# A change to a kernel

A Trainium2 kernel in raw Bass for eight cores. Each change is traced through the code before it is run; then its result is given, and at the end why.

## The inputs

From the reference program:

~~~python
kernel_name = 'mk_adaln_d1_jaxref_r4_85a4fd'
_drawn_inputs = setup_inputs
def setup_inputs(seed: int=0):
    np.random.seed(seed)
    _w = jnp.asarray
    def _L0_attn_setup():
        import jax, jax.numpy as jnp
        import numpy as np
        B, SQ, H = (2, 512, 512)
        NH = 16
        HN = H // NH
        key = jax.random.key(seed)
        ks = jax.random.split(key, 6)
        query = jax.random.normal(ks[0], (B, SQ, H), dtype=jnp.float32)
        k_in = jax.random.normal(ks[1], (B, SQ, H), dtype=jnp.float32)
        v_in = jax.random.normal(ks[2], (B, SQ, H), dtype=jnp.float32)
        Wqkv = jax.random.normal(ks[3], (3 * H, H), dtype=jnp.float32) * (1.0 / np.sqrt(H))
        Wproj = jax.random.normal(ks[4], (H, H), dtype=jnp.float32) * (1.0 / np.sqrt(H))
        bproj = jnp.zeros((H,), dtype=jnp.float32)
        return {'query': query, 'key': k_in, 'value': v_in, 'Wqkv': Wqkv, 'Wproj': Wproj, 'bproj': bproj}
    _L0_attn_in = _L0_attn_setup()
    def _L0_ffn_setup():
        import jax, jax.numpy as jnp
        import numpy as np
        DIM = 512
        HID = 1408
        ZERO_POINT = 128.0
        def _qlinear(x, wq, scale):
            W = (wq.astype(jnp.float32) - ZERO_POINT) * scale[:, None]
            return jnp.einsum('bsd,hd->bsh', x, W)
        key = jax.random.key(seed)
        ks = jax.random.split(key, 7)
        B, S = (4, 512)
        sg = jax.random.uniform(ks[1], (HID,)) * (0.02 / np.sqrt(DIM)) + 0.0001
        su = jax.random.uniform(ks[3], (HID,)) * (0.02 / np.sqrt(DIM)) + 0.0001
        sd = jax.random.uniform(ks[5], (DIM,)) * (0.02 / np.sqrt(HID)) + 0.0001
        return {'x': jax.random.normal(ks[0], (B, S, DIM), dtype=jnp.float32), 'wq_gate': jax.random.randint(ks[2], (HID, DIM), 0, 64, dtype=jnp.int32), 's_gate': sg, 'wq_up': jax.random.randint(ks[4], (HID, DIM), 0, 64, dtype=jnp.int32), 's_up': su, 'wq_down': jax.random.randint(ks[6], (DIM, HID), 0, 64, dtype=jnp.int32), 's_down': sd}
    _L0_ffn_in = _L0_ffn_setup()
    _L0_c = _w((lambda *s: np.random.randn(*s).astype(np.float32) * 0.05)(2, 512))
    _L0_wmod = _w((lambda *s: np.random.randn(*s).astype(np.float32) * 0.05)(512, 6 * 512) * 512 ** (-0.5))
    _d = {'L0_attn_query': _L0_attn_in['query'], 'L0_attn_key': _L0_attn_in['key'], 'L0_attn_value': _L0_attn_in['value'], 'L0_attn_Wqkv': _L0_attn_in['Wqkv'], 'L0_attn_Wproj': _L0_attn_in['Wproj'], 'L0_attn_bproj': _L0_attn_in['bproj'], 'L0_ffn_wq_gate': _L0_ffn_in['wq_gate'], 'L0_ffn_s_gate': _L0_ffn_in['s_gate'], 'L0_ffn_wq_up': _L0_ffn_in['wq_up'], 'L0_ffn_s_up': _L0_ffn_in['s_up'], 'L0_ffn_wq_down': _L0_ffn_in['wq_down'], 'L0_ffn_s_down': _L0_ffn_in['s_down'], 'L0_c': _L0_c, 'L0_wmod': _L0_wmod}
    _x0 = _d['L0_attn_query']
    _d['L0_attn_query'] = jax.random.normal(jax.random.fold_in(jax.random.key(seed), 1), (2, 1024, 512), dtype=_x0.dtype)
    del _x0
    return _d
def setup_inputs(seed=0):
    import zlib
    import numpy as np
    out = dict(_drawn_inputs(seed))
    spreads = {'L0_attn_bproj': (0.0, 0.334)}
    factors = {'L0_attn_Wqkv': 3.369,
     'L0_attn_Wproj': 3.366,
     'L0_ffn_s_gate': 8.0,
     'L0_ffn_s_up': 8.0,
     'L0_ffn_s_down': 8.0}
    for name, (base, spread) in spreads.items():
        noise = np.random.default_rng([zlib.crc32(name.encode()), seed]).standard_normal(out[name].shape)
        drawn = base * np.exp(spread * noise) if base else spread * noise
        out[name] = jnp.asarray(drawn.astype(out[name].dtype))
    for name, factor in factors.items():
        out[name] = (out[name] * factor).astype(out[name].dtype)
    return out
~~~

## The kernel

This version passes the check below. Parts that the changes do not touch are left out, as marked.

~~~python
import numpy as np
import concourse.bass as bass
import concourse.mybir as mybir
from concourse.bass_utils import run_bass_kernel_spmd
FP32 = mybir.dt.float32
FP32R = mybir.dt.float32r
INT32 = mybir.dt.int32
ALU = mybir.AluOpType
ACT = mybir.ActivationFunctionType
AX = mybir.AxisListType
CORES = 8
P = 128
B, SEQ, D = 2, 1024, 512
NTOK = B * SEQ
NH, HD = 16, 32
QUARTERS = CORES // B
OWN = SEQ // QUARTERS
OT = OWN // P
KT = D // P
CH_HEADS = NH // B
HG = P // HD
NHG = CH_HEADS // HG
NG = B * NHG
KV = CH_HEADS * HD
HID = 1408
HT = HID // P
BANK = 512
CH = BANK
NCH = NTOK // CH
CT = CH // P
NKT = SEQ // P
NMOD = 6
CA, SA, GA, GB, CB, SB = range(NMOD)
MOD_COLUMNS = (1, 0, 2, 5, 4, 3)
EPS = 1e-5
GATE_FLOOR = 0.25
ZERO_POINT = 128.0
EXACT_R = 2048.0
NORM = float(np.float32(1.0) / np.sqrt(np.float32(HD)))
USES = [("P", 0, CA), ("S", 0, CA), ("P", 0, SA), ("S", 0, SA), ("K", 0, 0), ("K", 0, 1), ("Q", 0, 0), ("V", 0, 0), ("V", 0, 1),
        ("K", 1, 0), ("K", 1, 1), ("V", 1, 0), ("P", 1, GA), ("V", 1, 1), ("P", 1, GB),
        ("K", 2, 0), ("K", 2, 1), ("Q", 2, 0), ("V", 2, 0), ("V", 2, 1), ("S", 2, GA), ("S", 2, GB),
        ("K", 3, 0), ("K", 3, 1), ("V", 3, 0), ("P", 3, CB), ("V", 3, 1), ("P", 3, SB)]
USE_AT = {use: n for n, use in enumerate(USES)}
STAGED = [use for use in USES if use[0] in "KQ"]
K_ROWS, Q_ROWS = (0, 0, 1), (0, 1, 0)
STACK = len(K_ROWS) * HD
ROUNDS = HG * OT * 2
UNITS = NG * NKT
PAIRS = UNITS // 2
PSLOTS = 4
PROJ_AT = {3 * NKT: 0, 3 * NKT + 2: 1}
LOW_ORDER = (2, 0, 3, 1)
CLOCK_STEPS = 6
PIECES = 8
PIECES_IN = {u: 1 for u in range(UNITS - 3 * PIECES, UNITS)}
assert sum(PIECES_IN.values()) == 3 * PIECES
ROUND_ORDER = [(g, h, qt, half) for b in range(B) for half in range(2)
               for g in range(b * NHG, (b + 1) * NHG) for h in range(HG) for qt in range(OT)]
FIRST_ROUND = {ch: ch * NHG * HG * OT for ch in range(NCH)}
LAST_ROUND = {g: max(n for n, r in enumerate(ROUND_ORDER) if r[0] == g) for g in range(NG)}
ROUNDS_IN = {("V", 1, 0): 5, ("P", 1, GA): 1, ("V", 1, 1): 5, ("P", 1, GB): 1, ("K", 2, 0): 2, ("K", 2, 1): 2,
             ("Q", 2, 0): 3, ("V", 2, 0): 5, ("V", 2, 1): 5, ("S", 2, GA): 1, ("S", 2, GB): 1, ("K", 3, 0): 1,
             ("K", 3, 1): 2, ("V", 3, 0): 6, ("P", 3, CB): 1, ("V", 3, 1): 6, ("P", 3, SB): 1}
TURN_X = (("V", 0, 0), ("V", 1, 0), ("K", 2, 1))
SECOND_SPLIT = (("V", 0, 0), ("V", 1, 0), ("Q", 2, 0))
VECTOR_SPLIT = 3
STATS_AT = (None, ("Q", 0, 0), ("K", 1, 1))
NORM_AT = (("K", 0, 1), ("K", 1, 0), ("V", 1, 1))
FIRST_TURN = ("K", 3, 0)
TURN_AT = NKT - 2
WP_HI_AT = (1, 2, 3, 4)
WP_LO_AT = (3, 3, 4, 5)
STEP_ROUNDS = (2, 2, 2, 2, 2, 2, 0, 0) + (2, 2, 0, 0, 0, 0, 0, 0)
assert sum(ROUNDS_IN.values()) + sum(STEP_ROUNDS) == NG * ROUNDS
def build(nc, x, cT, wmod, wq, wk, wv, wproj, bproj, wg, sg, wu, su, wd, sd, out):
    base = (nc.sbuf_base + 31) // 32 * 32
    mark = [base]
    def place(name, shape, dtype, at=None):
        size = 4 * int(np.prod(shape[1:]))
        where = mark[0] if at is None else at
        t = nc.alloc_sbuf_tensor_at(name, shape, dtype, offset=where)
        if at is None:
            mark[0] = where + (size + 31) // 32 * 32
        return t, where
    ident, _ = place("ident", [P, P], FP32)
    ones, _ = place("ones", [P, HD], FP32)
    quarter, _ = place("quarter", [P, HD], FP32)
    own_row, _ = place("own_row", [P, P], FP32)
    cond_in, _ = place("cond_in", [P, KT, B], FP32)
    cond, _ = place("cond", [P, KT, HD], FP32)
    partial, _ = place("partial", [P, 2, D], FP32)
    modcol, _ = place("modcol", [P, NMOD, KT, B], FP32)
    sg_col, _ = place("sg_col", [P, HT], FP32)
    su_col, _ = place("su_col", [P, HT], FP32)
    stats, _ = place("stats", [P, CT, 6], FP32)
    meanvar, _ = place("meanvar", [P, CT, 2], FP32)
    var_eps, _ = place("var_eps", [P, CT], FP32)
    rstd, _ = place("rstd", [P, CT], FP32)
    minus_half, _ = place("minus_half", [P, CT], FP32)
    half_max, _ = place("half_max", [P, NG, HG, OT, 2], FP32)
    nmax, _ = place("nmax", [P, 2, HG, OT], FP32)
    wmax, _ = place("wmax", [P, 3, PIECES], FP32)
    wmax1, _ = place("wmax1", [P, 1], FP32)
    wmax_row, _ = place("wmax_row", [1, P], FP32)
    wmax_all, _ = place("wmax_all", [1, 1], FP32)
    wide, _ = place("wide", [1, 1], INT32)
    k_stack, q_stack, at_kst, at_qst = [], [], [], []
    for b in range(B):
        t, at = place(f"k_stack{b}", [P, NHG, HG, SEQ], FP32R)
        k_stack.append(t), at_kst.append(at)
        t, at = place(f"q_stack{b}", [P, NHG, HG, OWN], FP32R)
        q_stack.append(t), at_qst.append(at)
    v, at_v = place("v", [P, NTOK // P, KV], FP32)
    wmod_sb, at_wmod = place("wmod_sb", [P, 2, KT, D], FP32)
    probs, _ = place("probs", [P, PSLOTS, HG, OWN], FP32, at=at_wmod)
    early = mark[0]
    xin, _ = place("xin", [P, 2, CT, D], FP32)
    hT_hi, _ = place("hT_hi", [P, 2, KT, CH], FP32R)
    hT_lo, at_lo = place("hT_lo", [P, 2, KT, CH], FP32R)
    hT_full, _ = place("hT_full", [P, 2, KT, CH], FP32, at=at_lo)
    w_hi, _ = place("w_hi", [P, 3, KT, KV], FP32R)
    w_lo, _ = place("w_lo", [P, 3, KT, KV], FP32R)
    gates, at_gates = place("gates", [P, 2, D], FP32)
    w_raw, at_wraw = place("w_raw", [P, 3, KT, KV], FP32)
    stage, _ = place("stage", [P, 2, 2, CH], FP32R, at=at_wraw)
    q_stage, _ = place("q_stage", [P, 2, CH], FP32R, at=at_wraw + 8 * KT * KV)
    gate_raw, _ = place("gate_raw", [P, 2, D], FP32, at=at_wraw + 8 * KT * KV)
    early_end = mark[0]
    assert early_end <= nc.sbuf_usable_end, (early_end, nc.sbuf_usable_end)
    mark[0] = early
    wp_raw, _ = place("wp_raw", [P, NG, D], FP32)
    wp_lo, _ = place("wp_lo", [P, NG, D], FP32R, at=early)
    wp_hi, _ = place("wp_hi", [P, NG, D], FP32R)
    assert 4 * NG * D <= 4 * CT * D
    ffn_at = []
    for j in range(2):
        ffn_at.append(place(f"ffn_raw{j}", [P, HT * D], INT32)[1])
    ffn_at.append(at_kst[0])
    ctx, _ = place("ctx", [P, OWN], FP32)
    rden, _ = place("rden", [P, OWN], FP32)
    ctx_hi, _ = place("ctx_hi", [P, 2, OWN], FP32R)
    ctx_lo, _ = place("ctx_lo", [P, 2, OWN], FP32R)
    bproj_bc, _ = place("bproj_bc", [P, D], FP32)
    sd_bc, _ = place("sd_bc", [P, D], FP32)
    assert mark[0] <= at_gates
    psum2, _ = place("psum2", [P, 2, HG, OWN], FP32, at=at_wraw)
    assert 2 * HG * OWN <= 2 * KT * KV
    ffn_raw = [place(f"ffn_int{j}", [P, HT * D], INT32, at=ffn_at[j])[0] for j in range(3)]
    ffn_w = [place(f"ffn_w{j}", [P, HT * D], FP32, at=ffn_at[j])[0] for j in range(3)]
    ffn_w_r = [place(f"ffn_w_r{j}", [P, HT * D], FP32R, at=ffn_at[j])[0] for j in range(3)]
    x1, _ = place("x1", [P, OT, D], FP32, at=at_kst[0] + 4 * HT * D)
    assert HT * D + OT * D <= NHG * HG * SEQ
    hs, _ = place("hs", [P, 2, HT, OWN], FP32R, at=at_kst[1])
    xs, _ = place("xs", [P, 2, KT, OWN], FP32R, at=at_kst[1] + 8 * HT * OWN)
    assert 2 * (HT + KT) * OWN <= NHG * HG * SEQ
    gsil, _ = place("gsil", [P, 2, OWN], FP32, at=at_v)
    gated, _ = place("gated", [P, 2, OWN], FP32, at=at_v + 8 * OWN)
    x2full, _ = place("x2full", [P, KT, OWN], FP32, at=at_v + 16 * OWN)
    xn2, _ = place("xn2", [P, OT, D], FP32, at=at_wmod)
    yy, _ = place("yy", [P, OT, D], FP32, at=at_wmod + 4 * OT * D)
    S = nc.alloc_psum_tensor("S", [P, HG, BANK], FP32)
    M = nc.alloc_psum_tensor("M", [P, 2, BANK], FP32)
    A = nc.alloc_psum_tensor("A", [P, 2, BANK], FP32)
    def sem(name):
        return nc.alloc_semaphore(name)
    c_loaded, small_loaded, own_loaded, wp_loaded, rows_loaded, stored = (sem(n) for n in (
        "c_loaded", "small_loaded", "own_loaded", "wp_loaded", "rows_loaded", "stored"))
# ... lines 169 to 172 left out
    wmod_loaded = [sem(f"wmod_loaded{i}") for i in range(2)]
    ffn_loaded = [sem(f"ffn_loaded{j}") for j in range(3)]
    consts_ready, selectors_ready, pool_chain, dve_chain, cond_ready = (sem(n) for n in (
        "consts_ready", "selectors_ready", "pool_chain", "dve_chain", "cond_ready"))
# ... lines 177 to 181 left out
    ones_ready, max_ready, max_done, nmax_ready, m_turned, mrow_ready = (sem(n) for n in (
        "ones_ready", "max_ready", "max_done", "nmax_ready", "m_turned", "mrow_ready"))
    scores_ready, exp_done, pair_done, pv_done, den_done = (sem(n) for n in (
        "scores_ready", "exp_done", "pair_done", "pv_done", "den_done"))
    rden_ready, ctx_ready, ctx_hi_ready, ctx_lo_ready = (sem(n) for n in (
        "rden_ready", "ctx_ready", "ctx_hi_ready", "ctx_lo_ready"))
    wp_gated, wp_hi_ready, wp_lo_ready, proj_ready, gates_sized, gates_ready, residual_ready = (sem(n) for n in (
        "wp_gated", "wp_hi_ready", "wp_lo_ready", "proj_ready", "gates_sized", "gates_ready", "residual_ready"))
    conv_ready, wide_conv_ready, rows_scaled = sem("conv_ready"), sem("wide_conv_ready"), sem("rows_scaled")
    wmax_ready, wmax_reduced, wmax_spread, wide_ready = (sem(n) for n in (
        "wmax_ready", "wmax_reduced", "wmax_spread", "wide_ready"))
    x1_ready, var2_ready, rstd2_ready, xn2_ready, x2T_ready, x2_hi, x2_full, x2_lo, x2_hi_late, x2_full_late, x2_lo_late = (sem(n) for n in (
        "x1_ready", "var2_ready", "rstd2_ready", "xn2_ready", "x2T_ready", "x2_hi", "x2_full", "x2_lo", "x2_hi_late", "x2_full_late", "x2_lo_late"))
    gate_done, up_done, silu_done, gated_ready, h_hi, h_lo, h_lo_last, down_done, y_scaled = (sem(n) for n in (
        "gate_done", "up_done", "silu_done", "gated_ready", "h_hi", "h_lo", "h_lo_last", "down_done", "y_scaled"))
    y_ready = [sem(f"y_ready{tt}") for tt in range(OT)]
    def wait(eng, semaphore, value):
        if value > 0:
            eng.wait_ge(semaphore, value)
    KINDS = ("K", "Q", "V")
    COPIED = 16 * len(K_ROWS) * HG
    def staging(use):
        kind, _, i = use
        return q_stage if kind == "Q" else stage[:, i, :, :]
    def restack_keys(eng, ch, rows):
        wait_evacuated(eng, ("K", ch, NHG - 1))
        at = ch % (NCH // B) * CH
        for row in rows:
            for h in range(HG):
                to = k_stack[ch // (NCH // B)][HD * row:HD * (row + 1), :, h, at:at + CH]
                of = stage[HD * h:HD * (h + 1), :, K_ROWS[row], :]
                eng.dma_start(to.bitcast(FP32), of.bitcast(FP32)).then_inc(k_restacked[ch], 16)
    def restack_queries(eng, b, rows):
        wait_evacuated(eng, ("Q", b * (NCH // B), 0))
        for row in rows:
            for h in range(HG):
                to = q_stack[b][HD * row:HD * (row + 1), :, h, :]
                of = q_stage[HD * h:HD * (h + 1), Q_ROWS[row], :].rearrange("d (g t) -> d g t", g=NHG)
                eng.dma_start(to.bitcast(FP32), of.bitcast(FP32)).then_inc(q_restacked[b], 16)
    def rounds_in(use):
        first = sum(ROUNDS_IN.get(u, 0) for u in USES[:USE_AT[use]])
        return range(first, first + ROUNDS_IN.get(use, 0))
    TURNED = rounds_in(FIRST_TURN).stop
    assert LAST_ROUND[0] < TURNED
    def rounds_of(u):
        first = sum(ROUNDS_IN.values()) + sum(STEP_ROUNDS[:u])
        return range(first, first + sum(STEP_ROUNDS[u:u + 1]))
    def sums_to(j):
        return sum(not direct(before) for before in range(j + 1))
    def direct(j):
        return 2 * j % NKT == NKT - 2
    def pieces_of(u):
        first = sum(PIECES_IN.get(before, 0) for before in range(u))
        return range(first, first + PIECES_IN.get(u, 0))
    def uses_of(ch):
        return [use for use in USES if use[1] == ch]
    def wait_evacuated(eng, use):
        n = USE_AT[use]
        eng.wait_ge(bank_free[n % 2], n // 2 + 1)
    def by_width(eng, program, wide_weights, weights):
        eng.wait_ge(wide_ready, 1)
        is_wide = eng.value_load(wide[0:1, 0:1])
        with eng.If(is_wide == 0):
            program(weights)
        with eng.Else():
            program(wide_weights)
    def if_wide(eng, program):
        eng.wait_ge(wide_ready, 1)
        is_wide = eng.value_load(wide[0:1, 0:1])
        with eng.If(is_wide != 0):
            program()
    columns_done, columns_ready = sem("columns_done"), sem("columns_ready")
    def gate_bank(ht):
        return A[:, 0, 0:OWN] if ht == 0 else S[:, ht % 2, 0:OWN]
    def up_bank(ht):
        return A[:, 1, 0:OWN] if ht == 0 else S[:, 2 + ht % 2, 0:OWN]
    block = nc.Block()
    block.__enter__()
    @block.sync
    def _(sp):
        def load_x(ch):
            wait(sp, xT_ready, (ch - 1) * KT)
            sp.dma_start(xin[:, ch % 2, :, :], x[ch]).then_inc(x_loaded[ch % 2], 16)
        def load_mod(n):
            wait(sp, use_done, USE_AT[next(use for use in USES if use[0] == "P" and use[2] == n - 2)] + 1 if n >= 2 else 0)
            sp.dma_start(wmod_sb[:, n % 2, :, :], wmod[n]).then_inc(wmod_loaded[n % 2], 16)
        def load_w(part):
            sp.dma_start(w_raw[:, part, :, :], (wk, wq, wv)[part]).then_inc(w_loaded[part], 16)
        sp.dma_start(cond_in[:, :, :], cT).then_inc(c_loaded, 16)
        load_x(0)
        load_mod(CA)
        load_mod(SA)
        load_w(KINDS.index("K"))
        load_x(1)
        load_w(KINDS.index("Q"))
        load_w(KINDS.index("V"))
        load_mod(GA)
        load_mod(GB)
        load_x(2)
        restack_keys(sp, 0, range(2))
        restack_queries(sp, 0, range(2))
        load_x(3)
        restack_keys(sp, 1, range(2))
        load_mod(CB)
        load_mod(SB)
        restack_keys(sp, 2, range(2))
        restack_queries(sp, 1, range(2))
        sp.wait_ge(xT_ready, 3 * KT)
        sp.dma_start(wp_raw[:, :, :], wproj).then_inc(wp_loaded, 16)
        restack_keys(sp, 3, range(2))
        sp.wait_ge(use_done, len(USES))
        sp.dma_start(ffn_raw[0][:, :], wg).then_inc(ffn_loaded[0], 16)
        sp.dma_start(ffn_raw[1][:, :], wu).then_inc(ffn_loaded[1], 16)
        sp.dma_start(bproj_bc[:, :], bproj.rearrange("(o n) -> o n", o=1).broadcast_to([P, D])).then_inc(rows_loaded, 16)
        sp.dma_start(sd_bc[:, :], sd.rearrange("(o n) -> o n", o=1).broadcast_to([P, D])).then_inc(rows_loaded, 16)
        sp.wait_ge(scores_ready, NHG * NKT)
        sp.dma_start(x1[:, :, :], x[0][:, 0:OT, :]).then_inc(own_loaded, 16)
        sp.dma_start(ffn_raw[2][:, :], wd).then_inc(ffn_loaded[2], 16)
        def reload_weights():
            sp.wait_ge(conv_ready, 3 * PIECES)
            for j, w in enumerate((wg, wu, wd)):
                sp.dma_start(ffn_raw[j][:, :], w).then_inc(ffn_loaded[j], 16)
        if_wide(sp, reload_weights)
        for tt in range(OT):
            sp.wait_ge(y_ready[tt], 1)
            sp.dma_start(out[tt * P:(tt + 1) * P, :], yy[:, tt, :]).then_inc(stored, 16)
        sp.wait_ge(stored, 16 * OT)
    @block.tensor
    def _(pe):
        def mod_partial(n, bank):
            for kt in range(KT):
                rows = slice(HD * kt, HD * (kt + 1))
                mm = pe.matmul(bank[rows, :], cond[:, kt, :], wmod_sb[:, n % 2, kt, :], start=True, stop=True, tile_position=(0, HD * kt))
            return mm
        def mod_sum(n, bank):
            if n in (GA, GB):
                return pe.matmul(bank, own_row[:, :], partial[:, n % 2, :], start=True, stop=True)
            for jt in range(KT):
                mm = pe.matmul(bank[:, jt * B:(jt + 1) * B], partial[:, n % 2, jt * P:(jt + 1) * P], quarter[:, 0:B], start=True, stop=True)
            return mm
        def turn_x(ch, tiles):
            pe.wait_ge(xn_ready, ch + 1)
            for kt in tiles:
                wait(pe, hT_full_ready, (ch - 1) * KT + kt + 1)
                if ch > VECTOR_SPLIT:
                    pe.wait_ge(hT_hi_ready, (ch - 1) * KT + kt + 1)
                for i in range(CT):
                    mm = pe.transpose(S[:, kt, i * P:(i + 1) * P], xin[:, ch % 2, i, kt * P:(kt + 1) * P], ident[:, :])
                mm.then_inc(xT_ready, 1)
        def three(target, left, right, kt, first, last):
            (left_hi, left_lo), (right_hi, right_lo) = left, right
            pe.matmul(target, left_lo, right_hi, start=first, stop=False)
            pe.matmul(target, left_hi, right_lo, start=False, stop=False)
            return pe.matmul(target, left_hi, right_hi, start=False, stop=last)
        def keys_high(n, tiles, rounds):
            _, ch, i = USES[n]
            for kt in tiles:
                pe.wait_ge(hT_hi_ready, ch * KT + kt + 1)
                for w in (w_hi, w_lo):
                    pe.matmul(A[:, n % 2, :], w[:, 0, kt, i * P:(i + 1) * P], hT_hi[:, ch % 2, kt, :], start=(kt == 0 and w is w_hi), stop=False)
                key_rounds(rounds, kt)
        def key_rounds(rounds, step):
            for left in rounds[step * len(rounds) // (2 * KT):(step + 1) * len(rounds) // (2 * KT)]:
                max_scores(left)
        def keys_low(n, rounds):
            _, ch, i = USES[n]
            for kt in range(KT):
                pe.wait_ge(hT_lo_ready, ch * KT + kt + 1)
                mm = pe.matmul(A[:, n % 2, :], w_hi[:, 0, kt, i * P:(i + 1) * P], hT_lo[:, ch % 2, kt, :], start=False, stop=(kt == KT - 1))
                if kt == KT - 1:
                    mm.then_inc(use_done, 1)
                key_rounds(rounds, KT + kt)
        def project(n):
            rounds = list(rounds_in(USES[n]))
            kind, ch, i = USES[n]
            bank, slot = A[:, n % 2, :], ch % 2
            wait(pe, bank_free[n % 2], n // 2)
            if kind == "P":
                pe.wait_ge(wmod_loaded[i % 2], 16 * (i // 2 + 1))
                mm = mod_partial(i, bank)
            elif kind == "S":
                wait_evacuated(pe, next(use for use in USES if use[0] == "P" and use[2] == i))
                mm = mod_sum(i, bank)
            else:
                part = KINDS.index(kind)
                if ch == 0:
                    pe.wait_ge(w_hi_ready[part], 1)
                    pe.wait_ge(w_lo_ready[part], 1)
                if kind == "K":
                    keys_high(n, range(KT // 2 if USES[n] == ("K", 0, 1) else 0, KT), rounds)
                    if USES[n] == ("K", 0, 0):
                        wait(pe, bank_free[(n + 1) % 2], (n + 1) // 2)
                        keys_high(n + 1, range(KT // 2), rounds)
                    keys_low(n, rounds)
                    return
                for tile in range(2):
                    for kt in range(KT):
                        if kind == "V":
                            at = (2 * i + tile) * P
                            left = [h[:, slot, kt, at:at + P] for h in (hT_hi, hT_lo)]
                            right = [w[:, part, kt, :] for w in (w_hi, w_lo)]
                            target = bank[:, tile * KV:(tile + 1) * KV]
                        else:
                            left = [w[:, part, kt, tile * P:(tile + 1) * P] for w in (w_hi, w_lo)]
                            right = [h[:, slot, kt, 0:OWN] for h in (hT_hi, hT_lo)]
                            target = bank[:, tile * OWN:(tile + 1) * OWN]
                        mm = three(target, left, right, kt, kt == 0, kt == KT - 1)
                        if tile == 1 and kt == KT - 1:
                            mm.then_inc(use_done, 1)
                        step = tile * KT + kt
                        for left in rounds[step * len(rounds) // (2 * KT):(step + 1) * len(rounds) // (2 * KT)]:
                            max_scores(left)
                return
            mm.then_inc(use_done, 1)
            for left in rounds:
                max_scores(left)
        def max_scores(n):
            g, h, qt, half = ROUND_ORDER[n]
# ... lines 400 to 408 left out
            pe.matmul(M[:, n % 2, :], q_stack[b][0:STACK, hg, h, qt * P:(qt + 1) * P],
                      k_stack[b][0:STACK, hg, h, half * BANK:(half + 1) * BANK], start=True, stop=True).then_inc(max_ready, 1)
        def turn_m(g, rounds):
            pe.wait_ge(nmax_ready, g + 1)
            pe.wait_ge(max_done, rounds)
            wait(pe, mrow_ready, g)
            for r in range(HG * OT):
                h, qt = r // OT, r % OT
                mm = pe.transpose(M[0:1, r // 4, r % 4 * P:(r % 4 + 1) * P], nmax[:, g % 2, h, qt:qt + 1], ident[:, :])
            mm.then_inc(m_turned, 1)
        def scores(u):
            g, kt = u // NKT, u % NKT
            b, hg = g // NHG, g % NHG
            if kt == 0:
                pe.wait_ge(mrow_ready, g + 1)
                pe.wait_ge(ones_ready, g + 1)
            wait(pe, exp_done, u - 1)
            for h in range(HG):
                mm = pe.matmul(S[:, u % 2 * 2 + h // 2, h % 2 * OWN:(h % 2 + 1) * OWN], k_stack[b][0:STACK + 1, hg, h, kt * P:(kt + 1) * P],
                               q_stack[b][0:STACK + 1, hg, h, :], start=True, stop=True)
            mm.then_inc(scores_ready, 1)
        def pv(u):
            g, kt = u // NKT, u % NKT
            b, hg = g // NHG, g % NHG
            pe.wait_ge(exp_done, u + 1)
            if kt == 0:
                wait(pe, ctx_ready, (g - 1) * OT)
            for h in range(HG):
                at = (hg * HG + h) * HD
                mm = pe.matmul(A[HD * h:HD * (h + 1), g % 2, 0:OWN], v[:, b * NKT + kt, at:at + HD], probs[:, u % PSLOTS, h, :],
                               start=(kt == 0), stop=(kt == NKT - 1), tile_position=(0, HD * h), skip_group_check=True)
            mm.then_inc(pv_done, 1)
        def den(j, tiles=range(2)):
# ... lines 442 to 448 left out
            for t, term in enumerate(terms):
                for h in range(HG):
                    mm = pe.matmul(A[HD * h:HD * (h + 1), g % 2, OWN:2 * OWN], ones[:, :], term[:, h, :],
                                   start=False, stop=(last and t == len(terms) - 1), tile_position=(0, HD * h), skip_group_check=True)
            if tiles[-1] == 1:
                mm.then_inc(den_done, 1)
        def proj(g):
            if g == 0:
                pe.wait_ge(wp_lo_ready, NG)
                pe.wait_ge(mrow_ready, NG)
            for tt in range(OT):
                pe.wait_ge(ctx_lo_ready, g * OT + tt + 1)
                tokens = slice(tt * P, (tt + 1) * P)
                three(M[:, tt, :], [c[:, g % 2, tokens] for c in (ctx_hi, ctx_lo)], [w[:, g, :] for w in (wp_hi, wp_lo)],
                      g, g == 0, g == NG - 1).then_inc(proj_ready, 1)
        def keep_clock(steps, bank):
            for _ in range(steps):
                pe.matmul(bank, ident[:, :], ident[:, :], start=True, stop=True)
        pe.wait_ge(consts_ready, 1)
        keep_clock(28, M[:, 0, 0:P])
# ... lines 469 to 522 left out
        for at, n in enumerate((CB, SB)):
# ... lines 524 to 530 left out
        def ffn(weights):
            def typed(a):
                return a if weights is ffn_w_r else a.bitcast(FP32)
            if weights is ffn_w:
                pe.wait_ge(wide_conv_ready, 3)
# ... lines 536 to 538 left out
            def gate_up(ht, w, bank):
                for h in range(2):
                    for kt in range(KT):
                        mm = pe.matmul(bank, w[:, kt, ht * P:(ht + 1) * P], typed(xs[:, h, kt, :]),
                                       start=(h + kt == 0), stop=(h * kt == KT - 1))
                return mm
            def down(ht, tt, parts=range(2)):
                for h in parts:
                    if ht < HT - 1:
                        pe.wait_ge((h_hi, h_lo)[h], ht + 1)
                    else:
                        pe.wait_ge((h_hi, h_lo_last)[h], (HT, 1)[h])
                    mm = pe.matmul(M[:, tt, :], typed(hs[:, h, ht, tt * P:(tt + 1) * P]), down_w[:, ht, :],
                                   start=(h + ht == 0), stop=(h * ht == HT - 1))
                return mm
# ... lines 554 to 584 left out
        pe.wait_ge(columns_ready, 2)
        by_width(pe, ffn, ffn_w, ffn_w_r)
    @block.scalar
    def _(act):
# ... lines 589 to 593 left out
        def high_w(part):
            act.wait_ge(w_loaded[part], 16)
            nc.scalar.activation(w_hi[:, part, :, :], w_raw[:, part, :, :], ACT.Copy).then_inc(w_hi_ready[part], 1)
# ... lines 597 to 633 left out
        def copy_m(g):
            act.wait_ge(m_turned, g + 1)
            nc.scalar.activation(q_stack[g // NHG][STACK:STACK + 1, g % NHG, :, :].rearrange("p h t -> p (h t)"),
                                 M[0:1, :, :].rearrange("p h t -> p (h t)"), ACT.Copy).then_inc(mrow_ready, 1)
        def convert_weights(n):
            j, piece = n // PIECES, n % PIECES
            at = slice(piece * HT * D // PIECES, (piece + 1) * HT * D // PIECES)
            act.wait_ge(wmax_ready, n + 1)
            nc.scalar.activation(ffn_w_r[j][:, at], ffn_raw[j][:, at], ACT.Copy, bias=-ZERO_POINT).then_inc(conv_ready, 1)
        def high_ctx(g):
            for half in range(OT):
                at = slice(half * P, (half + 1) * P)
                act.wait_ge(ctx_ready, g * OT + half + 1)
                wait(act, proj_ready, (g - 1) * OT)
                nc.scalar.activation(ctx_hi[:, g % 2, at], ctx[:, at], ACT.Copy).then_inc(ctx_hi_ready, 1)
# ... lines 649 to 654 left out
        for ch in range(NCH):
            for use in uses_of(ch)[4 if ch == 0 else 0:]:
# ... lines 657 to 667 left out
                if behind[0] == "Q":
                    restack_queries(act, ch // (NCH // B), range(2, 3))
        for u in range(UNITS):
            g, kt = u // NKT, u % NKT
# ... lines 672 to 704 left out
        for ht in range(HT + 1):
            if ht < HT:
                act.wait_ge(gate_done, ht + 1)
                wait(act, gated_ready, ht - 1)
                nc.scalar.activation(gsil[:, ht % 2, :], gate_bank(ht), ACT.Silu, scale=sg_col[:, ht:ht + 1]).then_inc(silu_done, 1)
            if ht >= 1:
                act.wait_ge(gated_ready, ht)
                nc.scalar.activation(hs[:, 0, ht - 1, :], gated[:, (ht - 1) % 2, :], ACT.Copy).then_inc(h_hi, 1)
    @block.vector
    def _(dve):
        links = [0]
        def link(instruction):
            links[0] += 1
            instruction.then_inc(dve_chain, 1)
            dve.wait_ge(dve_chain, links[0])
        def stats_x(ch, tiles=range(CT)):
            dve.wait_ge(x_loaded[ch % 2], 16 * (ch // 2 + 1))
            wait(dve, rstd_ready, ch)
            for i in tiles:
                last = nc.vector.bn_stats(stats[:, i, :], xin[:, ch % 2, i, :])
            if tiles[-1] < CT - 1:
                return
            link(last)
            for i in range(CT):
                last = nc.vector.bn_aggr(meanvar[:, i, :], stats[:, i, :])
            last.then_inc(var_ready, 1)
        def norm_x(ch):
            dve.wait_ge(rstd_ready, ch + 1)
            for i in range(CT):
                last = nc.vector.tensor_scalar(xin[:, ch % 2, i, :], xin[:, ch % 2, i, :], meanvar[:, i, 0:1], rstd[:, i:i + 1],
                                               ALU.subtract, ALU.mult)
            last.then_inc(xn_ready, 1)
        def copy_columns(n, bank):
            return nc.vector.tensor_scalar(modcol[:, n, :, :].rearrange("p t b -> p (t b)"), bank[:, 0:KT * B],
                                           1.0 if n in (CA, CB) else 0.0, None, ALU.add)
        def evacuate(n):
            kind, ch, i = USES[n]
            bank = A[:, n % 2, :]
            if kind == "S" and i not in (GA, GB):
                dve.wait_ge(use_done, n + 1)
                copy_columns(i, bank).then_inc(bank_free[n % 2], 1)
            if kind in "KQ":
                to = staging(USES[n])
                dve.wait_ge(part_hi, STAGED.index(USES[n]) + 1)
                nc.vector.scalar_tensor_tensor(to[:, 1, :], bank, NORM if kind == "Q" else 1.0, to[:, 0, :].bitcast(FP32),
                                               ALU.mult, ALU.subtract).then_inc(bank_free[n % 2], 1)
        def take_max(n):
            g, h, qt, half = ROUND_ORDER[n]
            dve.wait_ge(max_ready, n + 1)
            nc.vector.tensor_reduce(half_max[:, g, h, qt, half:half + 1], M[:, n % 2, :], AX.X, ALU.max).then_inc(max_done, 1)
            if n == LAST_ROUND[g]:
                dve.wait_ge(max_done, n + 1)
                wait(dve, m_turned, g - 1)
                nc.vector.tensor_reduce(nmax[:, g % 2, :, :], half_max[:, g, :, :, :], AX.X, ALU.max, negate=True).then_inc(nmax_ready, 1)
        def low_w():
            dve.wait_ge(w_hi_ready[0], 1)
            nc.vector.tensor_tensor(w_lo[:, 0, :, :], w_raw[:, 0, :, :], w_hi[:, 0, :, :].bitcast(FP32), ALU.subtract).then_inc(w_lo_ready[0], 1)
        def split_x(ch):
            def high(kt):
                dve.wait_ge(hT_full_ready, ch * KT + kt + 1)
                nc.vector.tensor_copy(hT_hi[:, ch % 2, kt, :], hT_full[:, ch % 2, kt, :]).then_inc(hT_hi_ready, 1)
            high(0)
            high(1)
            for kt in range(KT):
                dve.wait_ge(hT_hi_ready, ch * KT + kt + 1)
                nc.vector.tensor_tensor(hT_lo[:, ch % 2, kt, :], hT_full[:, ch % 2, kt, :], hT_hi[:, ch % 2, kt, :].bitcast(FP32),
                                        ALU.subtract).then_inc(hT_lo_ready, 1)
                if kt + 2 < KT:
                    high(kt + 2)
        def invert(g, half):
            at = slice(half * P, (half + 1) * P)
            dve.wait_ge(den_done, (g + 1) * NKT // 2)
            nc.vector.reciprocal(rden[:, at], A[:, g % 2, OWN + at.start:OWN + at.stop]).then_inc(rden_ready, 1)
        def scale_ctx(g, half):
            at = slice(half * P, (half + 1) * P)
            dve.wait_ge(pv_done, (g + 1) * NKT)
            dve.wait_ge(rden_ready, g * OT + half + 1)
            wait(dve, ctx_hi_ready, g * OT)
            wait(dve, ctx_lo_ready, g * OT)
            nc.vector.tensor_tensor(ctx[:, at], A[:, g % 2, at], rden[:, at], ALU.mult).then_inc(ctx_ready, 1)
        def low_ctx(g, half):
            at = slice(half * P, (half + 1) * P)
            dve.wait_ge(ctx_hi_ready, g * OT + half + 1)
            nc.vector.tensor_tensor(ctx_lo[:, g % 2, at], ctx[:, at], ctx_hi[:, g % 2, at].bitcast(FP32), ALU.subtract).then_inc(ctx_lo_ready, 1)
        gate_rows, gate_in = (t[:, :, :].rearrange("p g n -> p (g n)") for t in (gates, gate_raw))
        def size_gates():
            for n in (GA, GB):
                wait_evacuated(dve, ("S", 2, n))
            link(nc.vector.scalar_tensor_tensor(gate_rows, gate_in, -1.0, gate_in, ALU.mult, ALU.max))
        def sign_gates():
            nc.vector.tensor_scalar(gate_rows, gate_rows, GATE_FLOOR, 2.0, ALU.max, ALU.mult)
            nc.vector.tensor_scalar(gate_in, gate_in, 0.0, -0.5, ALU.is_ge, ALU.add).then_inc(gates_sized, 1)
        def scale_rows():
            dve.wait_ge(rows_loaded, 32)
            dve.wait_ge(gates_ready, 1)
            nc.vector.tensor_tensor(sd_bc[:, :], sd_bc[:, :], gates[:, 1, :], ALU.mult)
            nc.vector.tensor_tensor(bproj_bc[:, :], bproj_bc[:, :], gates[:, 0, :], ALU.mult).then_inc(rows_scaled, 1)
        def size_weights(j, piece):
            at = slice(piece * HT * D // PIECES, (piece + 1) * HT * D // PIECES)
            dve.wait_ge(ffn_loaded[j], 16)
            nc.vector.tensor_reduce(wmax[:, j, piece:piece + 1], ffn_raw[j][:, at], AX.X, ALU.max, apply_absolute_value=True).then_inc(wmax_ready, 1)
        def largest_weights():
            dve.wait_ge(wmax_ready, 3 * PIECES)
            nc.vector.tensor_reduce(wmax1[:, :], wmax[:, :, :], AX.XY, ALU.max).then_inc(wmax_reduced, 1)
        def find_width():
            dve.wait_ge(wmax_spread, 16)
            link(nc.vector.tensor_reduce(wmax_all[:, :], wmax_row[:, :], AX.X, ALU.max))
            nc.vector.tensor_scalar(wide[:, :], wmax_all[:, :], EXACT_R - ZERO_POINT, None, ALU.is_gt).then_inc(wide_ready, 1)
        def restore_weights():
            for j in range(3):
                dve.wait_ge(ffn_loaded[j], 32)
                nc.vector.tensor_scalar(ffn_w[j][:, :], ffn_raw[j][:, :], -ZERO_POINT, None, ALU.add).then_inc(wide_conv_ready, 1)
        dve.wait_ge(consts_ready, 1)
        link(nc.vector.tensor_reduce(quarter[:, :], ident[:, :].rearrange("p (j r) -> p r j", j=KT), AX.X, ALU.add))
        nc.vector.tensor_copy(own_row[:, :], quarter[:, 0:1].broadcast_to([P, P])).then_inc(selectors_ready, 2)
        stats_x(0)
        norm_x(0)
        for use in uses_of(0)[:4]:
            evacuate(USE_AT[use])
        low_w()
        split_x(0)
        stats_x(1, range(CT // 2))
        for ch in range(NCH):
            for use in uses_of(ch)[4 if ch == 0 else 0:]:
                for n in rounds_in(use):
                    take_max(n)
                evacuate(USE_AT[use])
                if use == ("K", 0, 0):
                    stats_x(1, range(CT // 2, CT))
                if use in NORM_AT:
                    norm_x(1 + NORM_AT.index(use))
                if use in TURN_X[:VECTOR_SPLIT - 1]:
                    split_x(1 + TURN_X.index(use))
                if use in STATS_AT:
                    stats_x(1 + STATS_AT.index(use))
                if use == ("S", 2, GB):
                    size_gates()
                if use == ("K", 3, 0):
                    sign_gates()
        for u in range(UNITS):
            g, kt = u // NKT, u % NKT
            for n in rounds_of(u):
                take_max(n)
            if kt in (3, 4) and g >= 1:
                invert(g - 1, kt - 3)
                scale_ctx(g - 1, kt - 3)
            if kt == 6 and g >= 1:
                for half in range(OT):
                    low_ctx(g - 1, half)
            if u == 2 * NKT + 2:
                scale_rows()
            for n in pieces_of(u):
                size_weights(n // PIECES, n % PIECES)
        largest_weights()
        for step, half in ((invert, 0), (scale_ctx, 0), (invert, 1), (low_ctx, 0), (scale_ctx, 1), (low_ctx, 1)):
            step(NG - 1, half)
        find_width()
        for tt in range(OT):
            dve.wait_ge(proj_ready, (NG - 1) * OT + tt + 1)
            link(nc.vector.bn_stats(stats[:, tt, :], M[:, tt, :]))
            nc.vector.bn_aggr(meanvar[:, tt, :], stats[:, tt, :]).then_inc(var2_ready, 1)
        for tt in range(OT):
            dve.wait_ge(rstd2_ready, tt + 1)
            nc.vector.tensor_scalar(xn2[:, tt, :], M[:, tt, :], meanvar[:, tt, 0:1], rstd[:, tt:tt + 1],
                                    ALU.subtract, ALU.mult).then_inc(xn2_ready, 1)
        dve.wait_ge(columns_done, 2)
        for at, n in enumerate((CB, SB)):
            copy_columns(n, A[:, 0, at * KT * B:(at + 1) * KT * B]).then_inc(columns_ready, 1)
        dve.wait_ge(columns_ready, 2)
        for n, kt in enumerate(range(KT // 2, KT)):
            dve.wait_ge(x2T_ready, KT + kt + 1)
            nc.vector.tensor_scalar(x2full[:, kt, :], S[:, kt, 0:OWN], modcol[:, CB, kt, 0:1],
                                    modcol[:, SB, kt, 0:1], ALU.mult, ALU.add).then_inc(x2_full_late, 1)
            dve.wait_ge(x2_full_late, n + 1)
            nc.vector.tensor_copy(xs[:, 0, kt, :], x2full[:, kt, :]).then_inc(x2_hi_late, 1)
        for n, kt in enumerate(range(KT // 2, KT)):
            dve.wait_ge(x2_hi_late, n + 1)
            nc.vector.tensor_tensor(xs[:, 1, kt, :], x2full[:, kt, :], xs[:, 0, kt, :].bitcast(FP32), ALU.subtract).then_inc(x2_lo_late, 1)
        if_wide(dve, restore_weights)
        dve.wait_ge(small_loaded, 32)
        for ht in range(HT):
            dve.wait_ge(up_done, ht + 1)
            dve.wait_ge(silu_done, ht + 1)
            wait(dve, h_lo, ht - 1)
            nc.vector.scalar_tensor_tensor(gated[:, ht % 2, :], up_bank(ht), su_col[:, ht:ht + 1], gsil[:, ht % 2, :],
                                           ALU.mult, ALU.mult).then_inc(gated_ready, 1)
        dve.wait_ge(h_hi, HT)
        nc.vector.tensor_tensor(hs[:, 1, HT - 1, :], gated[:, (HT - 1) % 2, :], hs[:, 0, HT - 1, :].bitcast(FP32), ALU.subtract).then_inc(h_lo_last, 1)
        dve.wait_ge(x1_ready, 1)
        for tt in range(OT):
            dve.wait_ge(down_done, tt + 1)
            nc.vector.tensor_tensor(yy[:, tt, :], M[:, tt, :], sd_bc[:, :], ALU.mult).then_inc(y_scaled, 1)
        dve.wait_ge(y_scaled, OT)
        for tt in range(1, OT):
            nc.vector.tensor_tensor(yy[:, tt, :], yy[:, tt, :], x1[:, tt, :], ALU.add).then_inc(y_ready[tt], 1)
    @block.gpsimd
    def _(pool):
        links = [0]
        def link(instruction):
            links[0] += 1
            instruction.then_inc(pool_chain, 1)
            pool.wait_ge(pool_chain, links[0])
# ... lines 907 to 912 left out
        def root(tiles, ready):
            link(nc.gpsimd.tensor_scalar(var_eps[:, tiles], meanvar[:, tiles, 1], EPS, None, ALU.add))
            nc.gpsimd.tensor_tensor(rstd[:, tiles], var_eps[:, tiles], minus_half[:, tiles], ALU.pow).then_inc(ready, 1)
        def low_x(ch):
            for kt in range(KT):
                n = ch * KT + kt
                pool.wait_ge(hT_hi_ready, n + 1)
                pool.wait_ge(hT_full_ready, n + 1)
                nc.gpsimd.tensor_tensor(hT_lo[:, ch % 2, kt, :], hT_full[:, ch % 2, kt, :], hT_hi[:, ch % 2, kt, :].bitcast(FP32),
                                        ALU.subtract).then_inc(hT_lo_ready, 1)
        def ones_row(g):
            nc.gpsimd.memset(k_stack[g // NHG][STACK:STACK + 1, g % NHG, :, :].bitcast(FP32), 1.0).then_inc(ones_ready, 1)
            pool.wait_ge(ones_ready, g + 1)
# ... lines 926 to 947 left out
        for j in range(PAIRS):
            if not direct(j):
                pool.wait_ge(exp_done, 2 * j + 2)
                wait(pool, den_done, j - 1)
                nc.gpsimd.tensor_tensor(psum2[:, j % 2, :, :], probs[:, 2 * j % PSLOTS, :, :], probs[:, (2 * j + 1) % PSLOTS, :, :],
                                        ALU.add).then_inc(pair_done, 1)
            for part in range(NG):
                if WP_LO_AT[part] == j:
                    pool.wait_ge(wp_hi_ready, part + 1)
                    nc.gpsimd.tensor_tensor(wp_lo[:, part, :], wp_raw[:, part, :], wp_hi[:, part, :].bitcast(FP32), ALU.subtract).then_inc(wp_lo_ready, 1)
            if j == 11:
                pool.wait_ge(own_loaded, 16)
                pool.wait_ge(rows_scaled, 1)
                for tt in range(OT):
                    nc.gpsimd.tensor_tensor(x1[:, tt, :], x1[:, tt, :], bproj_bc[:, :], ALU.add).then_inc(residual_ready, 1)
        pool.wait_ge(wmax_reduced, 1)
        with nc.allow_non_contiguous_dma("a single column"):
# ... lines 965 to 976 left out
        pool.wait_ge(y_scaled, 1)
        nc.gpsimd.tensor_tensor(yy[:, 0, :], yy[:, 0, :], x1[:, 0, :], ALU.add).then_inc(y_ready[0], 1)
    block.__exit__(None, None, None)
def split_inputs(a):
    def columns(w, tiles):
        return np.ascontiguousarray(w.reshape(tiles, P, -1).transpose(1, 0, 2))
    x, c = a["L0_attn_query"], a["L0_c"]
    w_heads = a["L0_attn_Wqkv"].reshape(NH, 3, HD, D)
    shared = {
# ... lines 986 to 988 left out
        "wu": columns(a["L0_ffn_wq_up"].T, KT).reshape(P, HT * D),
        "wd": columns(a["L0_ffn_wq_down"].T, HT).reshape(P, HT * D),
        "sg": np.ascontiguousarray(a["L0_ffn_s_gate"].reshape(HT, P).T),
        "su": np.ascontiguousarray(a["L0_ffn_s_up"].reshape(HT, P).T),
# ... lines 993 to 1009 left out
INPUTS = ("x", "cT", "wmod", "wq", "wk", "wv", "wproj", "bproj", "wg", "sg", "wu", "su", "wd", "sd")
def build_program(shapes):
    nc = bass.Bass("TRN2", target_bir_lowering=False)
    args = [nc.dram_tensor(name, shape, dtype, kind="ExternalInput").ap() for name, shape, dtype in shapes]
    out = nc.dram_tensor("out", (OWN, D), FP32, kind="ExternalOutput").ap()
    build(nc, *args, out)
    return nc
def kernel(**inputs):
    maps = split_inputs({name: np.asarray(a) for name, a in inputs.items()})
    nc = build_program([(name, maps[0][name].shape, mybir.dt.from_np(maps[0][name].dtype)) for name in INPUTS])
    result = run_bass_kernel_spmd(nc, maps, core_ids=list(range(CORES)))
    out = np.empty((B, SEQ, D), np.float32)
    for core in range(CORES):
        batch, quarter = core // QUARTERS, core % QUARTERS
        out[batch, quarter * OWN:(quarter + 1) * OWN] = result.results[core]["out"]
    return out
~~~

## The check

Each version is built for the chip and then run in the instruction-level simulator with its race detector on. The run must end, and the outputs must be finite and agree with the reference within bounds. A version can fail by a data race, a semaphore race, a deadlock, NaN or inf, wrong values, a read of memory that it has not written, or a refusal by the build. The simulator fills memory that was never written with NaN and refuses most reads of bytes that still belong to an earlier tile.

## Change 1, to the kernel above

~~~diff
--- before.py
+++ after.py
@@ -802,7 +802,7 @@
         def size_weights(j, piece):
             at = slice(piece * HT * D // PIECES, (piece + 1) * HT * D // PIECES)
             dve.wait_ge(ffn_loaded[j], 16)
-            nc.vector.tensor_reduce(wmax[:, j, piece:piece + 1], ffn_raw[j][:, at], AX.X, ALU.max, apply_absolute_value=True).then_inc(wmax_ready, 1)
+            nc.vector.tensor_scalar(ffn_w_r[j][:, at], ffn_raw[j][:, at], -ZERO_POINT, -1e30, ALU.add, ALU.max, accum_out=wmax[:, j, piece:piece + 1]).then_inc(wmax_ready, 1)
         def largest_weights():
             dve.wait_ge(wmax_ready, 3 * PIECES)
             nc.vector.tensor_reduce(wmax1[:, :], wmax[:, :, :], AX.XY, ALU.max).then_inc(wmax_reduced, 1)
~~~

### Trace

1. The diff has one hunk, in `size_weights(j, piece)` on the vector queue. A `tensor_reduce` (abs max of `ffn_raw[j][:, at]` into `wmax[:, j, piece:piece + 1]`) becomes a `tensor_scalar`. The new instruction reads the same slice, writes `ffn_w_r[j][:, at]`, and puts an accumulator output in the same `wmax` column. The semaphore `wmax_ready` and the wait on `ffn_loaded[j]` stay. No PSUM bank or shape changes.

2. Which bytes does the new write hit? `ffn_raw[j]` is placed INT32 at `ffn_at[j]`, and `ffn_w_r[j]` FP32R at the same `ffn_at[j]`. The slice is HT*D/8 = 5632/8 = 704 elements: piece 0 is 0..703, piece 4 is 2816..3519, piece 7 is 4928..5631. Each element is 4 bytes in both views, so the write is exactly in place and overwrites the integers it has read. No byte falls outside the slice, and no other piece is touched.

3. Are the operands legal? The input is int32 in SBUF with fp32 immediates, as in `restore_weights`. The output is FP32R in SBUF, like `hT_lo`, and the accumulator target is FP32 [128,1]. The Trainium skill's page on DVE scalar operands says the accumulator read fails a type check on int32 tensors. Here the tensor receiving the accumulator is FP32 and the main output is FP32R, and only the stream input is int32. A refusal stays a small possibility, but the printed operands do not establish one.

4. Is the in-place write ordered against the load? `dve.wait_ge(ffn_loaded[j], 16)` precedes it, and 16 is the full count of that one DMA. For j = 2 the area is `k_stack0`. The sync queue waits `scores_ready` >= NHG*NKT = 16 before issuing `x1` and then `wd`, so the DMA has already taken over those bytes. The new write comes later still, behind `ffn_loaded[2]`. No race follows here.

5. Who reads the slice next? `convert_weights(n)` on the scalar queue does `act.wait_ge(wmax_ready, n + 1)` and then `activation(ffn_w_r[j][:, at], ffn_raw[j][:, at], ACT.Copy, bias=-ZERO_POINT)`. For n = 0 the wait is 1, for n = 12 it is 13 (j = 1, piece 4), and for n = 23 it is 24. Each is met after the vector instruction of the same piece, so the ordering is sound: the activation reads after the vector write. The call sites are in left-out lines, but `reload_weights` waits `conv_ready` for 3*PIECES = 24, and `convert_weights` is the only printed increment of that semaphore.

6. What does the activation read? Its input is still the INT32 view. The bytes now hold an fp32 number, raw - 128. For raw = 0 that is -128.0 = 0xC3000000, which as a signed integer is -1023410176. For raw = 63 it is -65.0 = 0xC2820000, or -1031667712. The activation subtracts 128 and stores about -1.02e9 to -1.03e9, where the right weights are -128 to -65. All 24 pieces suffer this, on every core.

7. Can the wide branch undo it? The accumulator should hold the maximum of raw - 128, about -65. If it accumulated otherwise, for instance as a sum, the result would be still more negative. The test is `wmax_all > EXACT_R - ZERO_POINT` = 1920, so `wide` is 0. `if_wide(sp, reload_weights)` and `restore_weights` are skipped, and `by_width` runs `program(weights)` with `ffn_w_r`. The corrupted weights are therefore used.

8. Is the maximum itself a fault for these inputs? The absolute value is lost and the threshold moves by 128, but raw lies in 0..63, so both forms choose narrow. `largest_weights` waits for 24, and 24 increments still arrive, so no hang follows.

9. Do the values stay finite? Gate and up sums are at most about sqrt(512)*1.03e9 = 2.3e10. Times `sg` or `su` (at most about 8e-3) that is about 2e8. Their product is about 4e16. The down sum over 1408 terms with weights of 1e9 reaches at most about 6e28, below the fp32 limit of 3.4e38. Overflow is not expected, and SiLU at large negative inputs tends to zero. The output is enormous where gates are positive, and it is added to `x1`.

10. Weighing: the certain fault is the double conversion, in which integers are converted to floats in place and then read again as integers by `convert_weights`. It occurs on every schedule, with ordered accesses and intact semaphore counts. A build refusal over the accumulator form and a non-finite value inside SiLU are lesser possibilities. The forecast is a run that ends with finite, badly wrong outputs.

Verdict before the run: it gives wrong values (chance of passing: 3 in 100).

### Result

The version read memory that it had not written, or went out of bounds.

~~~text
RuntimeError: Attempt to read data for sbuf tensor ffn_int0_95 (id: 58) accessed memory that's potentially conflicting with
  - ffn_w_r0_101 (line 82, 
~~~

## Trying a fix

Step 6 found this fault. The read of `ffn_int0` is the activation's read through `ffn_raw[0]`, and the conflicting owner, `ffn_w_r0`, is what `size_weights` wrote. The simulator refuses that read instead of reinterpreting the bytes. The message is cut after line 82. `convert_weights` must read the converted view.

~~~diff
--- before.py
+++ after.py
@@ -640,5 +640,5 @@
             at = slice(piece * HT * D // PIECES, (piece + 1) * HT * D // PIECES)
             act.wait_ge(wmax_ready, n + 1)
-            nc.scalar.activation(ffn_w_r[j][:, at], ffn_raw[j][:, at], ACT.Copy, bias=-ZERO_POINT).then_inc(conv_ready, 1)
+            nc.scalar.activation(ffn_w_r[j][:, at], ffn_w_r[j][:, at].bitcast(FP32), ACT.Copy).then_inc(conv_ready, 1)
         def high_ctx(g):
             for half in range(OT):
~~~

The activation now reads `ffn_w_r`, the tensor that owns the bytes, and copies -128 to -65 unchanged; the zero point is subtracted once. `conv_ready` still reaches 24 in the same order, and no space is added. The signed maximum still selects narrow weights for inputs 0 to 63, though large negative integers would escape it. The remaining risk is how the accumulator form behaves, or a left-out reader of `ffn_raw`. Chance of passing: 85 in 100.

The patched version passed the check.

The run confirms that the activation's read through the integer name was the refused one: only that line changed. The wide branch is not exercised by inputs of 0 to 63, and the patched version was not run on a chip. The patch cures the fault and adds no wait. The scalar pass remains, as a copy in place. `size_weights` and `find_width` still need mending for integers below -1920, which the signed maximum misses.

## Why change 1 failed

The deciding rule comes from the check's own text: most reads are refused while their bytes belong to another tensor placed over them. Before the change the same activation also read one name and wrote the other. It was protected because the reduce wrote only `wmax`, so the bytes still belonged to the integer name when they were read. The code shows that a chip would be harmed too, since the fp32 bits of raw - 128 would be read as int32 and shifted again (not run).

The trace in hindsight. Steps 5 and 6 found the right pair of instructions, but step 6 treated "What does the activation read?" as arithmetic only. It never asked whether the simulator lets `ffn_raw[j]` be read once its bytes were written as `ffn_w_r[j]`. Step 2 noted the shared `ffn_at[j]` and closed it on footprint alone. Step 10 therefore ranked wrong values first, although the refusal comes at the read, before any output exists. Step 7's claim that the corrupted weights are used falls with it in this run, because the refused read stops the run before the matmuls of `ffn`.

Step 9 is also loose: it gives no ground for sqrt(512)*1.03e9 as a maximum. For a row of norm sqrt(512), weights near 1.03e9 allow about 5.3e11, before modulation. Carried through, that still gives roughly 2.5e31, under 3.4e38.

The weakness that step 8 names, the lost absolute value and the threshold moved by 128, is still in the patched version. On the positive side integers above 2048 still choose wide, and up to 2048 raw - 128 stays within the old limit of 1920. On the negative side nothing chooses wide.

To carry over. When a change writes bytes through one of several aliased tensor names, list each later read of those bytes and the name it uses. In this simulator most reads through the old name are refused before their wrong values can reach an output.
